# A change to a kernel

A Trainium2 kernel in Tile for eight cores. Each change is traced through the code before it is run; then its result is given, and at the end why.

## The inputs

From the reference program:

~~~python
kernel_name = 'mk_perceiver_d1_seqx_r2_e246e9'
~~~

The reference program's inputs, by name, type and shape, before any split over the cores:

~~~text
x: bfloat16 [8, 64, 512]
ctx_1024: bfloat16 [8, 1601, 512]
L0_xattn_Wq: bfloat16 [512, 512]
L0_xattn_bq: bfloat16 [512]
L0_xattn_Wk: bfloat16 [512, 512]
L0_xattn_bk: bfloat16 [512]
L0_xattn_Wv: bfloat16 [512, 512]
L0_xattn_bv: bfloat16 [512]
L0_xattn_Wo: bfloat16 [512, 512]
L0_xattn_bo: bfloat16 [512]
L0_attn_Wk: bfloat16 [512, 64]
L0_attn_Wv: bfloat16 [512, 64]
L0_attn_Wq: bfloat16 [8, 512, 64]
L0_attn_Wp: bfloat16 [512, 512]
L0_attn_bp: bfloat16 [512]
L0_ffn_rW: bfloat16 [512, 8]
L0_ffn_rb: bfloat16 [8]
L0_ffn_W1: bfloat16 [8, 512, 2048]
L0_ffn_b1: bfloat16 [8, 2048]
L0_ffn_W2: bfloat16 [8, 2048, 512]
L0_ffn_b2: bfloat16 [8, 512]
L0_ffn_sW1: bfloat16 [2, 512, 2048]
L0_ffn_sb1: bfloat16 [2, 2048]
L0_ffn_sW2: bfloat16 [2, 2048, 512]
L0_ffn_sb2: bfloat16 [2, 512]
~~~

## The kernel

This version passes the check below. Parts that the changes do not touch are left out, as marked.

~~~python
import concourse.bass as bass
from concourse import mybir
from concourse.masks import make_identity
F32 = mybir.dt.float32
BF = mybir.dt.bfloat16
ACT = mybir.ActivationFunctionType
ALU = mybir.AluOpType
AX = mybir.AxisListType
CORES = ("core_a", "core_b", "hbm")
PAIR4 = ("core_b", "hbm")
E = 512
NKV = 1601
NT = 13
NEG = -1.0e30
# ... lines 15 to 28 left out
def kv_rows(i):
    return 128 if i < 12 else 65
def kernel(tc, ins, outs):
# ... lines 32 to 36 left out
    with (
        tc.sbuf_pool(name="const", bufs=1) as cp,
        tc.sbuf_pool(name="wts", bufs=1) as wp,
    ):
        ident = cp.tile([128, 128], BF, name="ident")
        make_identity(nc, ident[:])
        ones = cp.tile([1, 128], BF, name="ones")
        nc.gpsimd.memset(ones[:], 1.0)
        eps = cp.tile([64, 1], F32, name="eps")
        nc.gpsimd.memset(eps[:], EPS)
        x_sb = cp.tile([64, E], BF, name="x_sb")
        ctx = wp.tile([128, NT, E], BF, name="ctx")
        body = g["ctx_1024"][0, 0:1536, :].rearrange("(p n) e -> p n e", n=12)
        def load_nat(name, eng):
            t = wp.tile([128, 4, E], BF, name="nat_" + name)
            eng.dma_start(out=t[:], in_=g[name][:, :].rearrange("(o p) e -> p o e", p=128))
            return t
        nc.scalar.dma_start(out=x_sb[:], in_=g["x"][0, :, :])
        wk = load_nat("L0_xattn_Wk", nc.sync)
        nc.scalar.dma_start(out=ctx[:, 0:2, :], in_=body[:, 0:2, :])
        nc.sync.dma_start(out=ctx[:, 2:4, :], in_=body[:, 2:4, :])
        wq = load_nat("L0_xattn_Wq", nc.scalar)
        wv = load_nat("L0_xattn_Wv", nc.sync)
        for a in range(4, 12, 4):
            nc.sync.dma_start(out=ctx[:, a : a + 4, :], in_=body[:, a : a + 4, :])
        nc.sync.dma_start(out=ctx[0:65, 12, :], in_=g["ctx_1024"][0, 1536:NKV, :])
        wo = load_nat("L0_xattn_Wo", nc.sync)
        def bcast(name, ap, n):
            t = cp.tile([n, E], BF, name=name)
            nc.gpsimd.dma_start(out=t[:], in_=ap.partition_broadcast(n))
            return t
        def row(name, ap):
            t = cp.tile([1, E], BF, name=name)
            nc.gpsimd.dma_start(out=t[:], in_=ap)
            return t
        def cols(name, ap, n):
            t = cp.tile([128, n], BF, name=name)
            nc.gpsimd.dma_start(out=t[:], in_=ap.rearrange("(o p) -> p o", p=128))
            f = cp.tile([128, n], F32, name=name + "f")
            nc.gpsimd.tensor_copy(f[:], t[:])
            return f
        bk = cols("bk", g["L0_xattn_bk"][:], 4)
        bq = cols("bq", g["L0_xattn_bq"][:], 4)
        bvr = row("bvr", g["L0_xattn_bv"][:][None, :])
        bvp = cp.tile([1, 2, 2, 4, 32], BF, name="bvp")
        for f in range(2):
            nc.gpsimd.tensor_copy(
                bvp[:, f], bvr[:].rearrange("p (f g e d) -> p f e g d", f=2, g=4, e=2)[:, f]
            )
        bo = row("bo", g["L0_xattn_bo"][:][None, :])
        bp = row("bp", g["L0_attn_bp"][:][None, :])
        b1 = cols("b1", g["L0_ffn_b1"][0, :], 16)
        sb1 = cols("sb1", g["L0_ffn_sb1"][0, :], 4)
        b2 = bcast("b2", g["L0_ffn_b2"][0, :], 128)
        sb2 = row("sb2", g["L0_ffn_sb2"][0, :][None, :])
        rb = cp.tile([128, 8], BF, name="rb")
        nc.gpsimd.dma_start(out=rb[:], in_=g["L0_ffn_rb"][:].partition_broadcast(128))
        awk = wp.tile([128, 4, 64], BF, name="awk")
        nc.sync.dma_start(out=awk[:], in_=g["L0_attn_Wk"][:, :].rearrange("(k p) d -> p k d", p=128))
        awv = wp.tile([128, 4, 64], BF, name="awv")
        nc.sync.dma_start(out=awv[:], in_=g["L0_attn_Wv"][:, :].rearrange("(k p) d -> p k d", p=128))
        awq = wp.tile([128, 4, 8, 64], BF, name="awq")
        for k in range(4):
            nc.sync.dma_start(
                out=awq[:, k, :, :],
                in_=g["L0_attn_Wq"][:, k * 128 : (k + 1) * 128, :].rearrange("h p d -> p h d"),
            )
        awp = wp.tile([128, 4, E], BF, name="awp")
        nc.sync.dma_start(out=awp[:], in_=g["L0_attn_Wp"][:, :].rearrange("(k p) d -> p k d", p=128))
        rw = wp.tile([128, 4, 8], BF, name="rw")
        nc.sync.dma_start(out=rw[:], in_=g["L0_ffn_rW"][:, :].rearrange("(k p) d -> p k d", p=128))
        sw1 = wp.tile([128, 4, E], BF, name="sw1")
        nc.sync.dma_start(out=sw1[:], in_=g["L0_ffn_sW1"][0, :, :].rearrange("(k p) d -> p k d", p=128))
        sw2 = wp.tile([128, 4, E], BF, name="sw2")
        nc.sync.dma_start(out=sw2[:], in_=g["L0_ffn_sW2"][0, :, :].rearrange("(k p) d -> p k d", p=128))
        w1 = wp.tile([128, 4, 2048], BF, name="w1")
        for k in range(4):
            nc.sync.dma_start(out=w1[:, k, :], in_=g["L0_ffn_W1"][0, k * 128 : (k + 1) * 128, :])
        w2 = wp.tile([128, 16, E], BF, name="w2")
        for k in range(0, 16, 4):
            nc.sync.dma_start(
# ... lines 118 to 290 stand in the diff
                    wo[:, :, (c // 2) * 256 : (c // 2) * 256 + 256].rearrange(
# ... lines 292 to 311 stand in the diff
                nc.gpsimd.affine_select(
                    out=mask[64 * h2 : 64 * h2 + 64],
                    in_=mask[64 * h2 : 64 * h2 + 64],
                    compare_op=ALU.is_ge,
                    fill=NEG,
                    base=0,
                    pattern=[[0, 4], [-1, 64]],
                    channel_multiplier=1,
# ... lines 320 to 347 stand in the diff
                    op=ALU.mult,
                )
# ... lines 350 to 389 stand in the diff
                start=True,
# ... lines 391 to 419 stand in the diff
                    bias=nmx[:, a : a + 1],
                    scale=512.0**-0.5,
# ... lines 422 to 461 stand in the diff
            (recv,) = cc.sems
            n = cc.remote_dma_broadcast_einops(every[:], mine[:], remote_sem=recv, repeat="R p k t -> S p R k t")
            cc.wait_inc(recv, n, acquire=[every[:]])
        with (
            tc.sbuf_pool(name="fo", bufs=1) as fp,
            tc.sbuf_pool(name="fa", bufs=1) as xp,
            tc.sbuf_pool(name="fs", bufs=2) as sp,
            tc.psum_pool(name="pf", bufs=3) as pm,
        ):
            part = [fp.tile([128, E], BF, name=f"part{j}") for j in range(4)]
            red = [fp.tile([16, E], BF, name=f"red{j}") for j in range(4)]
            fin = [fp.tile([16, E], BF, name=f"fin{j}") for j in range(4)]
            allf = [fp.tile([16, 8, E], BF, name=f"allf{j}") for j in range(4)]
            sw2h = xp.tile([128, 4, E], BF, name="sw2h")
            nc.gpsimd.tensor_scalar(sw2h[:], sw2[:], 0.5, None, op0=ALU.mult)
            hs = xp.tile([128, 4, 4, 8, 16], BF, name="hs")
            for o in range(4):
                p = pm.tile([128, 512], F32, name="p_h", tag="h")
                for k in range(4):
                    nc.tensor.matmul(
                        p[:].rearrange("p (r t) -> p r t", t=64),
                        sw1[:, k, o * 128 : (o + 1) * 128],
                        every[:, :, k, :],
                        start=k == 0,
                        stop=k == 3,
                    )
                nc.scalar.activation(
                    hs[:, o].rearrange("p j r a -> p r j a"),
                    p[:].rearrange("p (r j a) -> p r j a", j=4, a=16),
                    ACT.Gelu,
                    bias=sb1[:, o : o + 1],
                )
            wts = xp.tile([128, 4], F32, name="wts")
            xc = xp.tile([128, 4, 4, 128], BF, name="xc")
            for j in range(4):
                nc.vector.tensor_copy(
                    xc[:, j].rearrange("p k (r t) -> p r k t", t=16), every[:, :, :, 16 * j : 16 * j + 16]
                )
            pgt = pm.tile([128, 4, 8], F32, name="pgt", tag="g", bufs=1)
            for j in range(4):
                for k in range(4):
                    nc.tensor.matmul(pgt[:, j, :], xc[:, j, k, :], rw[:, k, :], start=k == 0, stop=k == 3)
            gt = xp.tile([128, 4, 8], F32, name="gt")
            nc.vector.tensor_tensor(gt[:], pgt[:], rb[:, None, :].broadcast_to([128, 4, 8]), op=ALU.add)
            m8 = xp.tile([128, 4, 8], F32, name="m8")
            for j in range(4):
                nc.vector.max(m8[:, j, :], gt[:, j, :])
            ge = xp.tile([128, 4], F32, name="ge")
            nc.vector.tensor_copy(ge[:, :, None], gt[:, :, bass.ds(pid, 1)])
            sel = xp.tile([128, 4], F32, name="sel")
            nc.vector.tensor_tensor(sel[:], ge[:], m8[:, :, 1], op=ALU.is_ge)
            msum = xp.tile([128, 4], F32, name="msum")
            nc.vector.tensor_tensor(msum[:], m8[:, :, 0], m8[:, :, 1], op=ALU.add)
            dlt = xp.tile([128, 4], F32, name="dlt")
            nc.vector.scalar_tensor_tensor(dlt[:], ge[:], 2.0, msum[:], op0=ALU.mult, op1=ALU.subtract)
            th = xp.tile([128, 4], F32, name="th")
            nc.scalar.activation(th[:], dlt[:], ACT.Tanh, scale=0.5)
            nc.vector.tensor_scalar(th[:], th[:], 0.5, 0.5, op0=ALU.mult, op1=ALU.add)
            nc.vector.tensor_tensor(wts[:], th[:], sel[:], op=ALU.mult)
            h = xp.tile([128, 16, 4, 8, 16], BF, name="h")
            ysh = xp.tile([128, 4, E], F32, name="ysh")
            def hidden(o):
                p = pm.tile([128, 512], F32, name="p_h2", tag="h")
                for k in range(4):
                    nc.tensor.matmul(
                        p[:].rearrange("p (r t) -> p r t", t=64),
                        w1[:, k, o * 128 : (o + 1) * 128],
                        every[:, :, k, :],
                        start=k == 0,
                        stop=k == 3,
                    )
                nc.scalar.activation(
                    h[:, o].rearrange("p j r a -> p r j a"),
                    p[:].rearrange("p (r j a) -> p r j a", j=4, a=16),
                    ACT.Gelu,
                    bias=b1[:, o : o + 1],
                )
            def shared_out(j):
                p1 = pm.tile([128, 512], F32, name="p_s", tag="s", bufs=1)
                nc.tensor.matmul(p1[:], ones[:], sb2h[:], start=True, stop=False)
# ... lines 542 to 545 left out
                nc.vector.scalar_tensor_tensor(
                    ysh[:, j, :], b2[:], wts[:, j : j + 1], p1[:], op0=ALU.mult, op1=ALU.add
# ... lines 548 to 552 left out
            for j in range(4):
                p2 = pm.tile([128, 512], F32, name="p_y", tag="y", bufs=2)
# ... lines 555 to 558 left out
                nc.vector.scalar_tensor_tensor(
                    part[j][:], p2[:], wts[:, j : j + 1], ysh[:, j, :], op0=ALU.mult, op1=ALU.add
# ... lines 561 to 566 left out
                ) as cc:
                    r1, r2 = cc.sems
                    n = cc.remote_dma_broadcast_einops(
                        red[j][:], part[j][:], remote_sem=r1, reduce="R (S a) f -> S a f", op=ALU.add
                    )
                    cc.wait_inc(r1, n, acquire=[red[j][:]], acquire_for_writing=[part[j][:]])
                    nc.vector.tensor_tensor(fin[j][:], red[j][:], x2r[:, j, :], op=ALU.add)
# ... lines 574 to 581 left out
~~~

## The check

Each version is built for the chip and then run in the instruction-level simulator with its race detector on. The run must end, and the outputs must be finite and agree with the reference within bounds. A version can fail by a data race, a semaphore race, a deadlock, NaN or inf, wrong values, a read of memory that it has not written, or a refusal by the build. The simulator fills memory that was never written with NaN and refuses most reads of bytes that still belong to an earlier tile. Tile gives a tile its slot at its first write; tiles of one tag take their slots in the order in which the code first writes them, while other ready work may be reordered; a deadlock over slots is found when the kernel is built.

## Change 1, to the kernel above

~~~diff
--- before.py
+++ after.py
@@ -118,173 +118,198 @@
                 out=w2[:, k : k + 4, :],
                 in_=g["L0_ffn_W2"][0, k * 128 : (k + 4) * 128, :].rearrange("(k p) d -> p k d", p=128),
             )
-        def layernorm(pool, src, outp, tag):
-            st = pool.tile([64, 6], F32, name="st_" + tag)
-            mv = pool.tile([64, 2], F32, name="mv_" + tag)
-            nc.vector.bn_stats(out=st[:], in_=src)
-            nc.vector.bn_aggr(out=mv[:], in_=st[:])
-            lv = pool.tile([64, 1], F32, name="lv_" + tag)
-            nc.scalar.activation(lv[:], mv[:, 1:2], ACT.Ln, bias=eps[:])
-            rs = pool.tile([64, 1], F32, name="rs_" + tag)
-            nc.scalar.activation(rs[:], lv[:], ACT.Exp, scale=-0.5)
-            nm = pool.tile([64, 1], F32, name="nm_" + tag)
-            nc.vector.scalar_tensor_tensor(nm[:], mv[:, 0:1], -1.0, rs[:], op0=ALU.mult, op1=ALU.mult)
-            nc.vector.tensor_scalar(
-                outp[:, 0:256], src[:, 0:256], mv[:, 0:1], rs[:], op0=ALU.subtract, op1=ALU.mult
-            )
-            nc.scalar.activation(outp[:, 256:512], src[:, 256:512], ACT.Identity, bias=nm[:], scale=rs[:])
         mine = cp.tile([128, 4, 64], BF, name="mine")
         every = cp.tile([128, 8, 4, 64], BF, name="every")
         x2b = cp.tile([64, E], BF, name="x2b")
         x2r = cp.tile([16, 4, E], BF, name="x2r")
+        V, A, T = nc.vector, nc.scalar, nc.tensor
+        def layernorm(pool, src, tag, between=None):
+            st = pool.tile([64, 6], F32, name="st_" + tag)
+            mv = pool.tile([64, 2], F32, name="mv_" + tag)
+            V.bn_stats(out=st[:], in_=src)
+            V.bn_aggr(out=mv[:], in_=st[:])
+            lv = pool.tile([64, 1], F32, name="lv_" + tag)
+            A.activation(lv[:], mv[:, 1:2], ACT.Ln, bias=eps[:])
+            rs = pool.tile([64, 1], F32, name="rs_" + tag)
+            A.activation(rs[:], lv[:], ACT.Exp, scale=-0.5)
+            if between is not None:
+                between()
+            nm = pool.tile([64, 1], F32, name="nm_" + tag)
+            V.scalar_tensor_tensor(nm[:], mv[:, 0:1], -1.0, rs[:], op0=ALU.mult, op1=ALU.mult)
+            ya = pool.tile([64, 256], BF, name="ya_" + tag)
+            yb = pool.tile([64, 256], BF, name="yb_" + tag)
+            A.activation(yb[:], src[:, 256:512], ACT.Identity, bias=nm[:], scale=rs[:])
+            V.tensor_scalar(ya[:], src[:, 0:256], mv[:, 0:1], rs[:], op0=ALU.subtract, op1=ALU.mult)
+            return ya, yb
         with (
             tc.sbuf_pool(name="xa", bufs=1) as xp,
             tc.sbuf_pool(name="xs", bufs=3) as sp,
             tc.psum_pool(name="pmm", bufs=3) as pm,
+            tc.manual_schedule(
+                engines={mybir.EngineType.PE, mybir.EngineType.Activation, mybir.EngineType.DVE}
+            ),
         ):
             def fill(w, m, n):
+                if n == 0:
+                    return
                 junk = pm.tile([128, 512], F32, name="junk", tag="sc")
                 for _ in range(n):
-                    nc.tensor.matmul(
+                    T.matmul(
                         junk[0 : w.shape[1], 0 : m.shape[1]], w, m, start=True, stop=True, skip_group_check=True
                     )
+            def copy(eng, dst, src):
+                if eng is A:
+                    A.copy(dst, src)
+                else:
+                    V.tensor_copy(dst, src)
             zero = xp.tile([128, 512], BF, name="zero")
-            nc.vector.memset(zero[:], 0.0)
-            fill(zero[:, 0:128], zero[:], 7)
-            flip = [0]
-            def evac(dst, src):
-                flip[0] += 1
-                if flip[0] % 2:
-                    nc.vector.tensor_copy(dst, src)
-                else:
-                    nc.scalar.copy(dst, src)
-            def transpose_w(nat, name, perm=False):
-                t = xp.tile([128, 4, E], BF, name="T_" + name, tag="T_wq" if name == "wo" else "T_" + name)
-                for c in range(4):
-                    p = pm.tile([128, E], BF, name="mm_b", tag="mm")
-                    for o in range(4):
-                        if perm:
-                            src = nat[:, o, c].rearrange("p g d -> p (g d)")
-                        else:
-                            src = nat[:, o, c * 128 : (c + 1) * 128]
-                        nc.tensor.transpose(p[:, o * 128 : (o + 1) * 128], src, ident[:])
-                    evac(t[:, c, :], p[:])
-                return t
+            V.memset(zero[:], 0.0)
+            vv = xp.tile([128, NT, 8, 66], BF, name="v")
+            V.memset(vv[:, :, :, 64:66], 1.0)
+            qbd = xp.tile([128, 4, 256], BF, name="qbd")
+            V.memset(qbd[:], 0.0)
+            wT = {
+                n: xp.tile([128, 4, E], BF, name="T_" + n, tag="T_wq" if n == "wo" else "T_" + n)
+                for n in ("wk", "wq", "wv", "wo")
+            }
             ctxT = xp.tile([128, 4, NT * 128], BF, name="ctxT")
             kT = xp.tile([128, 4, NT * 128], BF, name="kT")
-            v = xp.tile([128, NT, 8, 66], BF, name="v")
-            nc.vector.memset(v[:, :, :, 64:66], 1.0)
-            qbd = xp.tile([128, 4, 256], BF, name="qbd")
-            nc.vector.memset(qbd[:], 0.0)
-            def ctx_transpose(i):
+            wop = xp.tile([128, 4, 4, 4, 32], BF, name="wop")
+            def wt_job(nat, name, c, eng, tag="mm"):
+                p = pm.tile([128, E], BF, name="mm_b", tag=tag)
+                for o in range(4):
+                    if name == "wo":
+                        src = nat[:, o, c].rearrange("p g d -> p (g d)")
+                    else:
+                        src = nat[:, o, c * 128 : (c + 1) * 128]
+                    T.transpose(p[:, o * 128 : (o + 1) * 128], src, ident[:])
+                return lambda: copy(eng, wT[name][:, c, :], p[:])
+            def ctx_job(i, eng, tag="mm"):
                 r = kv_rows(i)
-                p = pm.tile([128, 4, 128], BF, name="mm_c", tag="mm")
+                p = pm.tile([128, 4, 128], BF, name="mm_c", tag=tag)
                 for c in range(4):
-                    nc.tensor.transpose(
-                        p[:, c, 0:r], ctx[0:r, i, c * 128 : (c + 1) * 128], ident[0:r, 0:r]
-                    )
-                nc.vector.tensor_copy(ctxT[:, :, i * 128 : i * 128 + r], p[:, :, 0:r])
-            def k_part(c, o):
+                    T.transpose(p[:, c, 0:r], ctx[0:r, i, c * 128 : (c + 1) * 128], ident[0:r, 0:r])
+                return lambda: copy(eng, ctxT[:, :, i * 128 : i * 128 + r], p[:, :, 0:r])
+            def k_job(c, o):
                 lo = c * 512
                 w = min(512, NKV - lo)
                 p = pm.tile([128, 512], F32, name="mm_k", tag="mm")
                 for k in range(4):
-                    nc.tensor.matmul(
+                    T.matmul(
                         p[:, 0:w],
-                        wkT[:, k, o * 128 : (o + 1) * 128],
+                        wT["wk"][:, k, o * 128 : (o + 1) * 128],
                         ctxT[:, k, lo : lo + w],
                         start=k == 0,
                         stop=k == 3,
                     )
-                nc.scalar.activation(kT[:, o, lo : lo + w], p[:, 0:w], ACT.Identity, bias=bk[:, o : o + 1])
-            def v_tile(i):
+                return lambda: A.activation(
+                    kT[:, o, lo : lo + w], p[:, 0:w], ACT.Identity, bias=bk[:, o : o + 1]
+                )
+            def v_job(i):
                 r = kv_rows(i)
                 p = pm.tile([128, 512], F32, name="mm_v", tag="mm")
                 for k in range(4):
-                    nc.tensor.matmul(
+                    T.matmul(
                         p[0:r, :],
                         ctxT[:, k, i * 128 : i * 128 + r],
-                        wvT[:, k, :],
+                        wT["wv"][:, k, :],
                         start=k == 0,
                         stop=k == 3,
                     )
-                src = p[0:r, :].rearrange("p (a d) -> p a d", d=64)
-                nc.vector.tensor_copy(v[0:r, i, :, 0:64], src)
-            wkT = transpose_w(wk, "wk")
-            fill(wk[:, 3, 0:128], wk[:, 3, :], 4)
+                return lambda: V.tensor_copy(
+                    vv[0:r, i, :, 0:64], p[0:r, :].rearrange("p (a d) -> p a d", d=64)
+                )
+            fill(zero[:, 0:128], zero[:], 7)
+            ev = [wt_job(wk, "wk", c, V if c % 2 == 0 else A) for c in range(3)]
+            e3 = wt_job(wk, "wk", 3, A, "sc")
+            def early():
+                ev[0]()
+                ev[1]()
+                ev[2]()
+            xa0, xb0 = layernorm(xp, x_sb[:], "0", early)
+            e3()
+            fill(wk[:, 3, 0:128], wk[:, 3, :], 3)
             for i in range(4):
-                ctx_transpose(i)
-            fill(ctx[:, 3, 0:128], ctx[:, 3, :], 4)
-            xln = xp.tile([64, E], BF, name="xln")
-            layernorm(xp, x_sb[:], xln[:], "0")
-            wqT = transpose_w(wq, "wq")
+                ctx_job(i, V if i % 2 == 0 else A, "sc" if i % 2 else "mm")()
+            for c in range(4):
+                wt_job(wq, "wq", c, V if c % 2 == 0 else A, "sc" if c % 2 else "mm")()
             xT = xp.tile([128, 4, 64], BF, name="xT")
             p = pm.tile([128, 4, 64], BF, name="mm_x", tag="mm")
             for c in range(4):
-                nc.tensor.transpose(p[:, c, :], xln[:, c * 128 : (c + 1) * 128], ident[0:64, 0:64])
-            nc.vector.tensor_copy(xT[:], p[:])
-            p = pm.tile([128, 4, 64], F32, name="mm_q", tag="mm")
+                T.transpose(p[:, c, :], (xa0, xb0)[c // 2][:, (c % 2) * 128 : (c % 2) * 128 + 128], ident[0:64, 0:64])
+            V.tensor_copy(xT[:], p[:])
+            ke = [k_job(0, 0)]
+            pq_ = pm.tile([128, 4, 64], F32, name="mm_q", tag="sc")
             for o in range(4):
                 for k in range(4):
-                    nc.tensor.matmul(
-                        p[:, o, :],
-                        wqT[:, k, o * 128 : (o + 1) * 128],
+                    T.matmul(
+                        pq_[:, o, :],
+                        wT["wq"][:, k, o * 128 : (o + 1) * 128],
                         xT[:, k, :],
                         start=k == 0,
                         stop=k == 3,
                     )
+            ke[0]()
             qb = xp.tile([128, 4, 64], F32, name="qb")
-            nc.vector.tensor_tensor(qb[:], p[:], bq[:, :, None].broadcast_to([128, 4, 64]), op=ALU.add)
+            V.tensor_tensor(qb[:], pq_[:], bq[:, :, None].broadcast_to([128, 4, 64]), op=ALU.add)
             for j in range(4):
-                nc.vector.tensor_scalar(
+                V.tensor_scalar(
                     qbd[32 * j : 32 * j + 32, :, 64 * j : 64 * j + 64],
                     qb[32 * j : 32 * j + 32, :, :],
                     32.0**-0.5,
                     None,
                     op0=ALU.mult,
                 )
-            for o in range(4):
-                k_part(0, o)
+            for o in range(1, 4):
+                k_job(0, o)()
             av = pm.tile([128, 2, 512], F32, name="av", tag="av", bufs=1)
-            def scores(i):
+            U = 2 * NT
+            stiles = {}
+            psc = {}
+            rtiles = {}
+            def sc(u):
+                i, hf = u // 2, u % 2
                 r = kv_rows(i)
-                s = sp.tile([128, 1024], BF, name="s")
-                for hf in range(2):
-                    pp = pm.tile([128, 512], F32, name="sc", tag="sc")
-                    for gg in range(2):
-                        gi = hf * 2 + gg
-                        nc.tensor.matmul(
-                            pp[0:r, gg * 256 : gg * 256 + 256],
-                            kT[:, gi, i * 128 : i * 128 + r],
-                            qbd[:, gi, :],
-                            start=True,
-                            stop=True,
-                        )
-                    t = sp.tile([128, 512], BF, name="t")
-                    if (2 * i + hf) % 5 == 4:
-                        nc.scalar.activation(t[0:r], pp[0:r], ACT.Relu, scale=-1.0)
-                    else:
-                        nc.vector.tensor_scalar(t[0:r], pp[0:r], -1.0, 0.0, op0=ALU.mult, op1=ALU.max)
-                    ln = sp.tile([128, 512], F32, name="ln")
-                    nc.scalar.activation(ln[0:r], t[0:r], ACT.Ln, bias=1.0)
-                    rr = sp.tile([128, 512], BF, name="rr")
-                    nc.scalar.activation(rr[0:r], ln[0:r], ACT.Exp, scale=-1.0)
-                    nc.vector.scalar_tensor_tensor(
-                        s[0:r, hf * 512 : hf * 512 + 512], pp[0:r], 1.0, rr[0:r], op0=ALU.add, op1=ALU.max
-                    )
-                return s
-            def attend(i, s):
+                pp = pm.tile([128, 512], F32, name="sc", tag="sc")
+                for gg in range(2):
+                    gi = hf * 2 + gg
+                    T.matmul(
+                        pp[0:r, gg * 256 : gg * 256 + 256],
+                        kT[:, gi, i * 128 : i * 128 + r],
+                        qbd[:, gi, :],
+                        start=True,
+                        stop=True,
+                    )
+                psc[u] = pp
+            def pre(u):
+                r = kv_rows(u // 2)
+                pp = psc[u]
+                t = sp.tile([128, 512], BF, name="t")
+                if u % 5 == 4:
+                    A.activation(t[0:r], pp[0:r], ACT.Relu, scale=-1.0)
+                else:
+                    V.tensor_scalar(t[0:r], pp[0:r], -1.0, 0.0, op0=ALU.mult, op1=ALU.max)
+                ln = sp.tile([128, 512], F32, name="ln")
+                A.activation(ln[0:r], t[0:r], ACT.Ln, bias=1.0)
+                rr = sp.tile([128, 512], BF, name="rr")
+                A.activation(rr[0:r], ln[0:r], ACT.Exp, scale=-1.0)
+                rtiles[u] = rr
+            def post(u):
+                r = kv_rows(u // 2)
+                s = sp.tile([128, 512], BF, name="s", bufs=14)
+                V.scalar_tensor_tensor(s[0:r], psc[u][0:r], 1.0, rtiles[u][0:r], op0=ALU.add, op1=ALU.max)
+                stiles[u] = s
+            def attend(i):
                 r = kv_rows(i)
                 for a in range(8):
-                    nc.tensor.matmul(
+                    T.matmul(
                         av[:, a // 4, (a % 4) * 65 : (a % 4) * 65 + 65],
-                        s[0:r, a * 128 : a * 128 + 128],
-                        v[0:r, i, a, 0:65],
+                        stiles[2 * i + a // 4][0:r, (a % 4) * 128 : (a % 4) * 128 + 128],
+                        vv[0:r, i, a, 0:65],
                         start=(i == 0 and a % 4 == 0),
                         stop=(i == NT - 1 and a % 4 == 3),
                         skip_group_check=True,
                     )
-            wop = xp.tile([128, 4, 4, 4, 32], BF, name="wop")
             for c in range(4):
                 nc.gpsimd.tensor_copy(
                     wop[:, :, c],
@@ -292,20 +317,6 @@
                         "p o (g b d) -> p o g b d", g=4, b=2
                     )[:, :, :, c % 2, :],
                 )
-            LA = 8
-            for i in range(NT):
-                s = scores(i)
-                if i == 0:
-                    wvT = transpose_w(wv, "wv")
-                    for n in range(4, 8):
-                        ctx_transpose(n)
-                if i + LA < NT:
-                    ctx_transpose(i + LA)
-                if i < 12:
-                    k_part(i // 4 + 1, i % 4)
-                v_tile(i)
-                attend(i, s)
-                s_last = s
             mask = cp.tile([128, 4, 64], BF, name="mask")
             nc.gpsimd.memset(mask[:], 0.0)
             for h2 in range(2):
@@ -320,28 +331,87 @@
                 )
             sb2h = cp.tile([1, E], BF, name="sb2h")
             nc.gpsimd.tensor_scalar(sb2h[:], sb2[:], 0.125, None, op0=ALU.mult)
-            woT = transpose_w(wop, "wo", perm=True)
+            bvb = xp.tile([128, 4, 64], BF, name="bvb")
+            def bv_job():
+                p = pm.tile([128, 4, 64], F32, name="mm_bv", tag="mm")
+                bvf = bvp[:].rearrange("p f e g d -> p (f e g d)")
+                for c in range(4):
+                    T.matmul(p[:, c, :], bvf[:, c * 128 : c * 128 + 128], ones[:, 0:64], start=True, stop=True)
+                return lambda: V.tensor_copy(bvb[:], p[:])
+            jobs = [(0.24, lambda c=c: wt_job(wv, "wv", c, V if c % 2 == 0 else A)) for c in range(4)]
+            def add_ctx(*idx):
+                for i in idx:
+                    jobs.append((0.27, lambda i=i: ctx_job(i, V)))
+            def add_k(c, *os):
+                for o in os:
+                    jobs.append((1.05 if c < 3 else 0.15, lambda c=c, o=o: k_job(c, o)))
+            def add_v(*idx):
+                for i in idx:
+                    jobs.append((1.05, lambda i=i: v_job(i)))
+                    jobs.append((0.54, i))
+            add_ctx(4, 5, 6, 7)
+            add_k(1, 0, 1, 2, 3)
+            add_v(0)
+            add_ctx(8, 9)
+            add_v(1)
+            add_ctx(10, 11)
+            add_k(2, 0)
+            add_v(2)
+            add_k(2, 1, 2, 3)
+            add_v(3)
+            add_ctx(12)
+            add_k(3, 0, 1, 2, 3)
+            add_v(4, 5, 6, 7, 8)
+            for c in range(4):
+                jobs.append((0.24, lambda c=c: wt_job(wop, "wo", c, V if c % 2 == 0 else A)))
+            jobs.append((0.15, bv_job))
+            add_v(9, 10, 11, 12)
+            STEP = sum(j[0] for j in jobs) / (U - 0.5)
+            pend = []
+            done = 0.0
+            sc(0)
+            sc(1)
+            pre(0)
+            for u in range(U):
+                if u + 2 < U:
+                    sc(u + 2)
+                if u + 1 < U:
+                    pre(u + 1)
+                post(u)
+                old, pend = pend, []
+                for e in old:
+                    e()
+                while jobs and (done < (u + 1) * STEP or u == U - 1):
+                    cost, f = jobs.pop(0)
+                    done += cost
+                    if isinstance(f, int):
+                        for e in pend:
+                            e()
+                        pend = []
+                        while 2 * f + 1 not in stiles:
+                            raise AssertionError("order")
+                        attend(f)
+                    else:
+                        if len(pend) == 2:
+                            pend.pop(0)()
+                        pend.append(f())
+            for e in pend:
+                e()
+            woT = wT["wo"]
             xacc = pm.tile([64, E], F32, name="xacc", tag="mm")
-            nc.tensor.matmul(xacc[:], ident[0:64, 0:64], x_sb[:], start=True, stop=False, skip_group_check=True)
-            nc.tensor.matmul(xacc[:], ones[:, 0:64], bo[:], start=False, stop=False, skip_group_check=True)
-            bvb = xp.tile([128, 4, 64], BF, name="bvb")
-            p = pm.tile([128, 4, 64], F32, name="mm_bv", tag="mm")
-            bvf = bvp[:].rearrange("p f e g d -> p (f e g d)")
-            for c in range(4):
-                nc.tensor.matmul(p[:, c, :], bvf[:, c * 128 : c * 128 + 128], ones[:, 0:64], start=True, stop=True)
-            nc.vector.tensor_copy(bvb[:], p[:])
-            for c in range(4):
-                nc.tensor.matmul(
-                    xacc[:], bvb[:, c, :], woT[:, c, :], start=False, stop=False, skip_group_check=True
-                )
+            def acc(w, m):
+                T.matmul(xacc[:], w, m, start=False, stop=False, skip_group_check=True)
+            T.matmul(xacc[:], ident[0:64, 0:64], x_sb[:], start=True, stop=False, skip_group_check=True)
+            acc(ones[:, 0:64], bo[:])
+            for c in range(3):
+                acc(bvb[:, c, :], woT[:, c, :])
             avv = av[:, :, 0:260].rearrange("p b (a d) -> p b a d", d=65)
-            fill(s_last[0:65, 0:128], s_last[0:65, 0:512], 8)
             rden = xp.tile([128, 2, 4], F32, name="rden")
-            nc.vector.reciprocal(rden[:], avv[:, :, :, 64])
+            V.reciprocal(rden[:], avv[:, :, :, 64])
             cn = xp.tile([128, 2, 4, 32], BF, name="cn")
             for h2 in range(2):
                 sl = slice(64 * h2, 64 * h2 + 64)
-                nc.vector.tensor_tensor(
+                V.tensor_tensor(
                     cn[sl],
                     avv[sl, :, :, 32 * h2 : 32 * h2 + 32],
                     rden[sl, :, :, None].broadcast_to([64, 2, 4, 32]),
@@ -350,40 +420,22 @@
             cT = xp.tile([128, 2, 128], BF, name="cT")
             p = pm.tile([128, 2, 128], BF, name="mm_ct", tag="mm")
             for hf in range(2):
-                nc.tensor.transpose(p[:, hf, :], cn[:, hf, :, :].rearrange("p a d -> p (a d)"), ident[:])
-            nc.vector.tensor_copy(cT[:], p[:])
-            fill(cn[:, 0].rearrange("p a d -> p (a d)"), woT[:, 0, :], 2)
+                T.transpose(p[:, hf, :], cn[:, hf, :, :].rearrange("p a d -> p (a d)"), ident[:])
+            V.tensor_copy(cT[:], p[:])
+            acc(bvb[:, 3, :], woT[:, 3, :])
             for c in range(4):
-                nc.tensor.matmul(
-                    xacc[:],
-                    cT[:, c // 2, (c % 2) * 64 : (c % 2) * 64 + 64],
-                    woT[:, c, :],
-                    start=False,
-                    stop=False,
-                    skip_group_check=True,
-                )
-            fill(cT[:, 1, :], woT[:, 0, :], 10)
-            yln = xp.tile([64, E], BF, name="yln")
-            layernorm(xp, xacc[:], yln[:], "1")
+                acc(cT[:, c // 2, (c % 2) * 64 : (c % 2) * 64 + 64], woT[:, c, :])
+            fill(cT[:, 1, :], woT[:, 0, :], 6)
+            ya, yb = layernorm(xp, xacc[:], "1")
             yT = xp.tile([128, 4, 64], BF, name="yT")
             p = pm.tile([128, 4, 64], BF, name="p_yt", tag="sc")
             for c in range(4):
-                nc.tensor.transpose(p[:, c, :], yln[:, c * 128 : (c + 1) * 128], ident[0:64, 0:64])
-            nc.vector.tensor_copy(yT[:], p[:])
-            fill(yln[:, 0:128], yln[:], 2)
-            pq = [pm.tile([64, 4, 64], F32, name=f"pq{i}", tag="sc") for i in range(2)]
+                T.transpose(p[:, c, :], (ya, yb)[c // 2][:, (c % 2) * 128 : (c % 2) * 128 + 128], ident[0:64, 0:64])
+            V.tensor_copy(yT[:], p[:])
             pk = pm.tile([64, 2, 64], F32, name="pk", tag="mm")
-            for k in range(4):
-                nc.tensor.matmul(pk[:, 0, :], awk[:, k, :], yT[:, k, :], start=k == 0, stop=k == 3)
-            for k in range(4):
-                nc.tensor.matmul(pk[:, 1, :], yT[:, k, :], awv[:, k, :], start=k == 0, stop=k == 3)
-            for h in range(8):
-                for k in range(4):
-                    nc.tensor.matmul(
-                        pq[h // 4][:, h % 4, :], awq[:, k, h, :], yT[:, k, :], start=k == 0, stop=k == 3
-                    )
+            pq = [pm.tile([64, 4, 64], F32, name=f"pq{i}", tag=("mm", "sc")[i]) for i in range(2)]
             pS = pm.tile([128, 4, 64], F32, name="pS", tag="sc")
-            nc.tensor.matmul(
+            T.matmul(
                 pS[:].rearrange("p a d -> p (a d)"),
                 ident[:],
                 mask[:].rearrange("p a d -> p (a d)"),
@@ -391,29 +443,40 @@
                 stop=False,
                 skip_group_check=True,
             )
+            for k in range(4):
+                T.matmul(pk[:, 0, :], awk[:, k, :], yT[:, k, :], start=k == 0, stop=k == 3)
+            for k in range(4):
+                T.matmul(pk[:, 1, :], yT[:, k, :], awv[:, k, :], start=k == 0, stop=k == 3)
+            for h in range(8):
+                for k in range(4):
+                    T.matmul(
+                        pq[h // 4][:, h % 4, :], awq[:, k, h, :], yT[:, k, :], start=k == 0, stop=k == 3
+                    )
             kv_sb = xp.tile([64, 2, 64], BF, name="kv_sb")
-            nc.scalar.copy(kv_sb[:], pk[:])
-            q_sb = xp.tile([64, 8, 64], BF, name="q_sb")
-            nc.vector.tensor_copy(q_sb[:, 0:4, :], pq[0][:])
-            nc.scalar.copy(q_sb[:, 4:8, :], pq[1][:])
+            A.copy(kv_sb[:], pk[:])
+            q0 = xp.tile([64, 4, 64], BF, name="q0")
+            q1 = xp.tile([64, 4, 64], BF, name="q1")
+            V.tensor_copy(q0[:], pq[0][:])
+            A.copy(q1[:], pq[1][:])
             for a in range(4):
-                nc.tensor.matmul(
+                T.matmul(
                     pS[:, a, :],
-                    q_sb[:, 2 * a : 2 * a + 2, :].rearrange("p a d -> p (a d)"),
+                    (q0, q1)[a // 2][:, (a % 2) * 2 : (a % 2) * 2 + 2, :].rearrange("p a d -> p (a d)"),
                     kv_sb[:, 0, :],
                     start=False,
                     stop=True,
                     skip_group_check=True,
                 )
-            fill(q_sb[:, 6:8, :].rearrange("p a d -> p (a d)"), awp[0:64, 0, :], 12)
+            T.matmul(xacc[:], ones[:, 0:64], bp[:], start=False, stop=False, skip_group_check=True)
+            fill(q1[:, 2:4, :].rearrange("p a d -> p (a d)"), awp[0:64, 0, :], 6)
             mx = xp.tile([128, 4], F32, name="mx")
-            nc.vector.tensor_reduce(mx[:], pS[:], axis=AX.X, op=ALU.max)
+            V.tensor_reduce(mx[:], pS[:], axis=AX.X, op=ALU.max)
             nmx = xp.tile([128, 4], F32, name="nmx")
-            nc.vector.tensor_scalar(nmx[:], mx[:], -(512.0**-0.5), None, op0=ALU.mult)
+            V.tensor_scalar(nmx[:], mx[:], -(512.0**-0.5), None, op0=ALU.mult)
             ex = xp.tile([128, 4, 64], F32, name="ex")
             sme = xp.tile([128, 4], F32, name="sme")
             for a in range(4):
-                nc.scalar.activation(
+                A.activation(
                     ex[:, a, :],
                     pS[:, a, :],
                     ACT.Exp,
@@ -422,40 +485,38 @@
                     accum_out=sme[:, a : a + 1],
                 )
             rse = xp.tile([128, 4], F32, name="rse")
-            nc.vector.reciprocal(rse[:], sme[:])
+            V.reciprocal(rse[:], sme[:])
             pb = xp.tile([128, 4, 64], BF, name="pb")
-            nc.vector.tensor_tensor(pb[:], ex[:], rse[:, :, None].broadcast_to([128, 4, 64]), op=ALU.mult)
+            V.tensor_tensor(pb[:], ex[:], rse[:, :, None].broadcast_to([128, 4, 64]), op=ALU.mult)
             pT = pm.tile([64, 4, 128], BF, name="pT", tag="sc")
             for a in range(4):
-                nc.tensor.transpose(pT[:, a, :], pb[:, a, :], ident[:])
+                T.transpose(pT[:, a, :], pb[:, a, :], ident[:])
             pT_sb = xp.tile([64, 4, 2, 64], BF, name="pT_sb")
-            nc.vector.tensor_copy(pT_sb[:].rearrange("p a b d -> p (a b d)"), pT[:].rearrange("p a d -> p (a d)"))
-            fill(pb[:, 2:4, :].rearrange("p a d -> p (a d)"), awp[:, 0, :], 2)
+            V.tensor_copy(pT_sb[:].rearrange("p a b d -> p (a b d)"), pT[:].rearrange("p a d -> p (a d)"))
+            fill(pb[:, 2:4, :].rearrange("p a d -> p (a d)"), awp[:, 0, :], 1)
             po = pm.tile([128, 4, 64], F32, name="po", tag="mm")
             for h2 in range(2):
-                nc.tensor.matmul(
+                T.matmul(
                     po[64 * h2 : 64 * h2 + 64, :, :],
                     kv_sb[:, 1, :],
                     pT_sb[:, :, h2, :],
                     start=True,
                     stop=True,
                 )
-            nc.tensor.matmul(xacc[:], ones[:, 0:64], bp[:], start=False, stop=False, skip_group_check=True)
             o_sb = xp.tile([128, 4, 64], BF, name="o_sb")
-            nc.vector.tensor_copy(o_sb[:], po[:])
+            V.tensor_copy(o_sb[:], po[:])
             for a in range(4):
-                nc.tensor.matmul(
+                T.matmul(
                     xacc[:], o_sb[:, a, :], awp[:, a, :], start=False, stop=a == 3, skip_group_check=True
                 )
-            fill(o_sb[:, 2:4, :].rearrange("p a d -> p (a d)"), awp[:, 0, :], 11)
-            zln = xp.tile([64, E], BF, name="zln")
-            layernorm(xp, xacc[:], zln[:], "2")
+            fill(o_sb[:, 2:4, :].rearrange("p a d -> p (a d)"), awp[:, 0, :], 6)
+            za, zb = layernorm(xp, xacc[:], "2")
             p = pm.tile([128, 4, 64], BF, name="p_zt", tag="mm")
             for c in range(4):
-                nc.tensor.transpose(p[:, c, :], zln[:, c * 128 : (c + 1) * 128], ident[0:64, 0:64])
-            nc.vector.tensor_copy(mine[:], p[:])
-            fill(zln[:, 384:512], zln[:], 14)
-            nc.scalar.copy(x2b[:], xacc[:])
+                T.transpose(p[:, c, :], (za, zb)[c // 2][:, (c % 2) * 128 : (c % 2) * 128 + 128], ident[0:64, 0:64])
+            V.tensor_copy(mine[:], p[:])
+            fill(zb[:, 0:128], awp[0:64, 0, :], 8)
+            A.copy(x2b[:], xacc[:])
             for j in range(4):
                 nc.sync.dma_start(out=x2r[:, j, :], in_=x2b[16 * j : 16 * j + 16, :])
         with tc.collective(replica_groups=[list(range(8))], shared_outs=[every[:]], sems=1) as cc:
~~~

### Trace

Step 1. Hunks in order.
- `layernorm` now returns two half tiles `ya_`/`yb_` (64x256 BF) and takes a `between` callback.
- `tc.manual_schedule` covers PE, Activation and DVE, so these three issue in the order of the code.
- `fill` returns early for n == 0, and `copy` picks V or A.
- `transpose_w`, `ctx_transpose`, `k_part`, `v_tile` become `wt_job`, `ctx_job`, `k_job`, `v_job`. Each emits PE work at once and returns a lambda that evacuates PSUM. Tags are "mm" and "sc", 3 slots each, beside `av` (2 banks).
- `scores` is split into `sc`/`pre`/`post`; `s` becomes 128x512 with `bufs=14`.
- The LA loop is replaced by a priced `jobs` list with `pend`.
- `bvb`, `wo` transposes and `xacc` move; `q_sb` becomes `q0`/`q1`; `pq[0]` takes tag "mm"; the `pS` mask matmul and the `bp` matmul move; fill counts change.

Step 2. PSUM slots in the prologue. Tag sc: junk, the wk c=3 transpose, junk, then ctx 1, ctx 3, wq 1, wq 3, `mm_q`. Tag mm: wk 0..2, ctx 0, 2, wq 0, 2, `mm_x`, `mm_k`. Could a PE write need a slot whose reader stands later in the code? For wk, three mm slots are held until `early()`, and c=3 uses sc, so no fourth mm write precedes the evacuations. `ke[0]` is held while `pq_` (sc) is written; a different tag. No cycle. Banks: 3 + 3 + 2 = 8, which is what PSUM holds per partition.

Step 3. The score ring. `sc(0)`, `sc(1)`, `pre(0)`; at u=0 `sc(2)`, `pre(1)`, `post(0)`. At trip u the tiles u, u+1, u+2 are live, and `sc(u+2)` reuses the slot of u-1, whose last reader `post(u-1)` was emitted in the trip before. Three slots suffice, for u=1, u=12 and u=23 alike.

Step 4. Is `raise AssertionError("order")` reachable? Sum of costs: eight 0.24 = 1.92, nine ctx 2.43, eight k at 1.05 = 8.40, four at 0.15 = 0.60, thirteen v plus attend at 1.59 = 20.67, bv 0.15. Total 34.17, so STEP = 34.17/25.5 = 1.34. A job is popped at u = floor(done before it / 1.34). attend(0): 7.29, u=5, needs 1. attend(6): 22.98, u=17, needs 13. attend(10): 30.45, u=22, needs 21. attend(11): 32.04, u=23, needs 23. attend(12): 33.63, u=25, needs 25. `post(u)` precedes the job loop, so the assertion stays quiet.

Step 5. The `s` ring of 14. `post(14)` reuses the slot of s 0, freed by attend(0) at u=5. `post(20)` needs attend(3), popped at 17.34, u=12. `post(25)` needs attend(5), 21.39, u=15. All earlier in the code.

Step 6. Does `sc` read `kT` before its write? `sc(8)` (i=4) comes at u=6; the k(1) jobs are popped at u=1, 2, 3, 3 and evacuated by the start of u=4. `sc(16)` comes at u=14; k(2) ends at u=11. `sc(24)` comes at u=22; k(3) is popped at u=13. In time.

Step 7. Does `k_job` read `ctxT` before its write? The writer of columns 128i.. of a queued context tile is the lambda returned by `ctx_job`, emitted when `pend` is drained; right before another job runs that is `if len(pend) == 2: pend.pop(0)()` and then `pend.append(f())`. So when `f()` runs, one older job may still be unevacuated.
Trip u=0, limit 1.34: wv 0..3 bring done to 0.96, ctx 4 to 1.23, ctx 5 (1.23 < 1.34) to 1.50. The four wv evacuations have been popped; `pend` is [ctx4, ctx5].
Trip u=1, limit 2.68: `old` emits the evacuations of ctx4 and ctx5. ctx6 runs (done 1.77), ctx7 runs (done 2.04); `pend` = [ctx6, ctx7]. Next is k_job(1, 0), 2.04 < 2.68, same trip. Length is 2, so only ctx6's copy is emitted. Then `f()` issues four matmuls with `ctxT[:, k, lo : lo + w]`, lo=512, w=512, columns 512..1023. Columns 896..1023 belong to ctx7, whose copy `ctxT[:, :, i * 128 : i * 128 + r]` still sits in `pend`.

Step 8. Does anything else order or fill those bytes? No memset of `ctxT` is printed; `zero`, `vv[...,64:66]` and `qbd` are the memsets. The prologue writes columns 0..511 only. Dependencies follow the order of the code, so the later ctx7 copy merely becomes a write after the matmul's read; no wait can make the matmul see it. PE keeps the matmul ahead of nothing that would help: the copy is on DVE and is emitted afterwards. The read finds memory never written.

Step 9. Is this a lone place? Trip u=7, limit 10.72: ctx10 (9.96), ctx11 (10.23), k_job(2, 0) (10.50) fall together; `pend` = [ctx10, ctx11], ctx10 is popped, columns 1408..1535 are unwritten when read. Trip u=13, limit 18.76: ctx12 (17.88) then k_job(3, 0) (18.15); `pend` has length 1, nothing is popped, columns 1536..1600 are unwritten. The same pattern three times.

Step 10. Other readers. `v_job(0)` reads columns 0..127 and `wT["wv"]`, evacuated long before. `attend(f)` is preceded by a full flush of `pend`, so `vv` is written. `wT["wo"]` and `bvb` are read after the final drain. T_wo takes T_wq's slot after the last `mm_q` matmul. These close.

Step 11. The tail. `xacc` holds one mm slot; `mm_ct`, `pk` and `pq[0]` follow. `po` is the next mm write and reuses the slot of `pk`, read by `A.copy(kv_sb[:], pk[:])`, which precedes it. `pS` stays live in sc while junk is written; `pq[1]` has been copied before. No cycle seen.

Step 12. Weighing. The certain fault on every schedule is k_job(1, 0) at u=1 reading `ctxT` columns 896..1023 before any write. Since the simulator fills such bytes with NaN, NaN in `kT` and the outputs would follow from it, but the unwritten read comes first. The forecast is a failure as a read of unwritten memory, with NaN as the neighbouring label.

Verdict before the run: it reads memory that it has not written, or goes out of bounds (chance of passing: 4 in 100).

### Result

The version read memory that it had not written, or went out of bounds.

~~~text
concourse.bass_interp.WorkerFailure: Worker process crashed during simulation: 1 (exit code 1), 2 (exit code 1), 3 (exit code 1), 4 (exit code 1), 5 (exit code 1), 6 (exit code 1), 7 (exit code 1), 8 (exit code 1)
Worker 1 raised RuntimeError: Attempt to read data for sbuf tensor ctxT_211 (id: 50) accessed memory that's partially uninitialized
(The other workers' errors are in this exception's `raised`, and on stderr.)
~~~

## Trying a fix

Steps 7 and 9 found this fault: the partially uninitialized `ctxT_211` is `ctxT`, read by `k_job(1, 0)`, `k_job(2, 0)` and `k_job(3, 0)` while a context copy sits in `pend`. A repair must emit all pending copies before each group's first key matmul; a drain there covers all three.

~~~diff
--- before.py
+++ after.py
@@ -343,7 +343,11 @@
                 for i in idx:
                     jobs.append((0.27, lambda i=i: ctx_job(i, V)))
+            def drained_k(c, o):
+                while o == 0 and pend:
+                    pend.pop(0)()
+                return k_job(c, o)
             def add_k(c, *os):
                 for o in os:
-                    jobs.append((1.05 if c < 3 else 0.15, lambda c=c, o=o: k_job(c, o)))
+                    jobs.append((1.05 if c < 3 else 0.15, lambda c=c, o=o: drained_k(c, o)))
             def add_v(*idx):
                 for i in idx:
~~~

The jobs with o equal to 0 now empty `pend`, so every `ctxT` column of chunks 1, 2 and 3 has its writer earlier in the code. The list is emptied in place, so the outer append still reaches it. Costs and job order stay, and fewer mm tiles are held, so the score, `s` and PSUM rings keep their margins. The remaining risk is a fault in the tail that the early stop hid; none shows in the printed lines. Chance of passing: 88 in 100.

The patched version passed the check.

The run bears out the cause, and the patch cures the fault: each late `ctxT` copy now precedes its group's first key matmul in the code. It was not run on a chip. Only the jobs with o equal to 0 lose the deferral of queued copies, and all that they flush there are copies the group reads. `v_job` and the other jobs keep theirs, and no further place needs mending.

## Why change 1 failed

The rule, from the code: a PSUM result reaches `ctxT` only when the lambda that `ctx_job` returned is called, so a `k_job` must be emitted after every such call for its columns. Before the change, `ctx_transpose` held its own `nc.vector.tensor_copy`, ahead of every `k_part` that needed it. On a chip (not run) the matmul would take whatever the bytes held, since the copy comes after it in the code, so `kT` would be wrong.

The trace in hindsight. Step 7 decided it, and its count holds. Step 6 is false in "evacuated by the start of u=4": k_job(1, 3) is popped at u=3, and `old, pend = pend, []` stands after `post(u)`, so its copy comes after `sc(6)`, `pre(5)` and `post(4)` of trip 4; `sc(8)` at u=6 still follows it. Step 8's list of the memsets leaves out those of `ones`, `eps` and `mask`; none of them touches `ctxT`, so its conclusion stands. Step 9's further cases, k_job(2, 0) at u=7 and k_job(3, 0) at u=13, recount correctly; the patched version drains `pend` before all three. Step 11's reuse of the slot of `pk` rests on a guess about which free slot is taken. No deciding line was left out.

To carry over. When a change splits a job into work emitted now and a deferred copy held in a queue, list for each later consumer which copies are still queued when it is emitted, and count the queue by hand at the first consumer that needs the newest one.
